# A change to a kernel

A Trainium2 kernel in Tile for eight cores. Each change is traced through the code before it is run; then its result is given, and at the end why.

## The inputs

From the reference program:

~~~python
kernel_name = 'mk_recurrent_d2_jaxref_r8_0e0e1d'
~~~

The reference program's inputs, by name, type and shape, before any split over the cores:

~~~text
L0_attn_x: bfloat16 [4, 1024, 128]
L0_attn_Wk: bfloat16 [128, 128]
L0_attn_Wq: bfloat16 [128, 128]
L0_attn_Wv: bfloat16 [128, 128]
L0_attn_Wa: bfloat16 [128, 128]
L0_attn_Wb: bfloat16 [128, 128]
L0_ffn_w1_w: bfloat16 [512, 128]
L0_ffn_w1_s: bfloat16 [512]
L0_ffn_w2_w: bfloat16 [512, 128]
L0_ffn_w2_s: bfloat16 [512]
L0_ffn_h1_w: bfloat16 [512, 512]
L0_ffn_h1_s: bfloat16 [512]
L0_ffn_h2_w: bfloat16 [512, 512]
L0_ffn_h2_s: bfloat16 [512]
L0_ffn_w3_w: bfloat16 [128, 512]
L0_ffn_w3_s: bfloat16 [128]
L1_attn_Wq: bfloat16 [128, 512]
L1_attn_bq: bfloat16 [512]
L1_attn_Wk: bfloat16 [128, 512]
L1_attn_bk: bfloat16 [512]
L1_attn_Wv: bfloat16 [128, 512]
L1_attn_bv: bfloat16 [512]
L1_attn_Wo: bfloat16 [512, 128]
L1_attn_bo: bfloat16 [128]
L1_attn_alpha: bfloat16 [8, 64]
L1_attn_aug_param: bfloat16 [1, 8, 64]
L1_attn_ln_scale: bfloat16 [128]
L1_attn_ln_bias: bfloat16 [128]
L1_ffn_W_qkv: bfloat16 [128, 384]
L1_ffn_b_qkv: bfloat16 [384]
L1_ffn_W_gate: bfloat16 [128, 8]
L1_ffn_b_gate: bfloat16 [8]
L1_ffn_W_experts: bfloat16 [8, 128, 128]
L1_ffn_b_experts: bfloat16 [8, 128]
~~~

## The kernel

This version passes the check below.

~~~python
from contextlib import ExitStack
import concourse.tile as tile
import concourse.bass as bass
from concourse import mybir
from concourse.libnrt import PhysicalAddress, get_dma_mask_from_physical, logical_to_physical_core_id
from concourse.kernels.custom_comms.operand import DstId, remote_transfer
AF = mybir.ActivationFunctionType
ALU = mybir.AluOpType
AX = mybir.AxisListType
ENG = mybir.EngineType
F32 = mybir.dt.float32
BF = mybir.dt.bfloat16
I32 = mybir.dt.int32
U32 = mybir.dt.uint32
UNSAFE = 4096.0 * 8.0
PIECES = ((0, 1), (2,), (3,))
def input_shard_spec():
    return {"L0_attn_x": (("core_a", "core_b"), "hbm", None)}
def kernel(tc, ins, outs):
    nc = tc.nc
    V, S, G, T = nc.vector, nc.scalar, nc.gpsimd, nc.tensor
    out = outs[0].rearrange("b s d -> (b s) d").rearrange("(r p) d -> p r d", p=128)
    x = ins["L0_attn_x"]
    def bc(ap, shape):
        return ap.to_broadcast(shape)
    with tc.sbuf_pool(name="cst", bufs=1) as cp, tc.sbuf_pool(name="wrk", bufs=2) as wp, \
            ExitStack() as l0x, tc.psum_pool(name="ps", bufs=3) as ps, \
            tc.psum_pool(name="pm", bufs=2) as pmp:
        def sb(name, shape, dt=BF):
            return cp.tile(shape, dt, name=name)
        l0p = l0x.enter_context(tc.sbuf_pool(name="l0", bufs=1))
        def sb0(name, shape, dt=BF):
            return l0p.tile(shape, dt, name=name)
        def psS():
            return ps.tile([128, 2, 512], F32, name="psS", tag="S")
        keep = [0]
        def psm(shape=(128, 512), dt=F32):
            pm = pmp.tile(list(shape), dt, name="psm", tag="m")
            for _ in range(keep[0]):
                T.matmul(pm[:], wz[:, 0:128], wz[:], start=True, stop=True)
            keep[0] = 0
            return pm
        def W(n, f, *a):
            def go():
                keep[0] = n
                f(*a)
            return go
        xin = sb("xin", [128, 4, 128])
        nc.sync.dma_start(out=xin[:], in_=x[0].rearrange("(t p) d -> p t d", t=4))
        wz = sb("wz", [128, 512])
        V.memset(wz[:], 0.0)
        eps0 = sb("eps0", [128, 1], F32)
        V.memset(eps0[:], 1e-5)
        junk = sb("junk", [128, 4], F32)
        def load(eng, name, shape, src, dt=BF, mk=sb):
            t = mk("w_" + name, shape, dt)
            eng.dma_start(out=t[:], in_=src)
            return t
        r4 = "(p c) i -> p c i"
        w1n = load(S, "w1", [128, 4, 128], ins["L0_ffn_w1_w"].rearrange(r4, c=4), mk=sb0)
        w2n = load(S, "w2", [128, 4, 128], ins["L0_ffn_w2_w"].rearrange(r4, c=4), mk=sb0)
        wq0 = load(nc.sync, "wq0", [128, 128], ins["L0_attn_Wq"][:, :], mk=sb0)
        wa0 = load(nc.sync, "wa0", [128, 128], ins["L0_attn_Wa"][:, :], mk=sb0)
        wk0 = load(nc.sync, "wk0", [128, 128], ins["L0_attn_Wk"][:, :], mk=sb0)
        wb0 = load(nc.sync, "wb0", [128, 128], ins["L0_attn_Wb"][:, :], mk=sb0)
        h1n = load(nc.sync, "h1", [128, 4, 512], ins["L0_ffn_h1_w"].rearrange(r4, c=4), mk=sb0)
        scb = sb("scb", [128, 5, 4])
        for k, nm in enumerate(["w1_s", "w2_s", "h1_s", "h2_s"]):
            nc.sync.dma_start(out=scb[:, k, :], in_=ins["L0_ffn_" + nm].rearrange("(p c) -> p c", c=4))
        wv0 = load(nc.sync, "wv0", [128, 128], ins["L0_attn_Wv"][:, :], mk=sb0)
        h2n = load(nc.sync, "h2", [128, 4, 512], ins["L0_ffn_h2_w"].rearrange(r4, c=4), mk=sb0)
        w3n = load(nc.sync, "w3", [128, 512], ins["L0_ffn_w3_w"][:, :], mk=sb0)
        nc.sync.dma_start(out=scb[:, 4, 0:1], in_=ins["L0_ffn_w3_s"].rearrange("(p c) -> p c", c=1))
        wqkv = load(nc.sync, "wqkv", [128, 384], ins["L1_ffn_W_qkv"][:, :])
        rows = sb("rows", [1, 640])
        R_BQKV, R_BG, R_BO = 0, 384, 512
        for off, src in [(R_BQKV, ins["L1_ffn_b_qkv"]), (R_BG, ins["L1_ffn_b_gate"]), (R_BO, ins["L1_attn_bo"])]:
            n = src.shape[0]
            nc.sync.dma_start(out=rows[0:1, off:off + n], in_=src[None, :])
        pcb = sb("pcb", [128, 5, 4])
        for k, src in enumerate([ins["L1_attn_bq"], ins["L1_attn_bk"], ins["L1_attn_bv"]]):
            nc.sync.dma_start(out=pcb[:, k, :], in_=src.rearrange("(p c) -> p c", c=4))
        nc.sync.dma_start(out=pcb[:, 3, :], in_=ins["L1_attn_alpha"].rearrange("h d -> (h d)").rearrange("(p c) -> p c", c=4))
        nc.sync.dma_start(out=pcb[:, 4, :], in_=ins["L1_attn_aug_param"].rearrange("o h d -> (o h d)").rearrange("(p c) -> p c", c=4))
        wq1 = load(nc.sync, "wq1", [128, 512], ins["L1_attn_Wq"][:, :])
        wk1 = load(nc.sync, "wk1", [128, 512], ins["L1_attn_Wk"][:, :])
        wv1 = load(nc.sync, "wv1", [128, 512], ins["L1_attn_Wv"][:, :])
        alb = sb("alb", [128, 512])
        nc.sync.dma_start(out=alb[:], in_=ins["L1_attn_alpha"].rearrange("h d -> (h d)")[None, :].to_broadcast([128, 512]))
        wg = load(nc.sync, "wg", [128, 8], ins["L1_ffn_W_gate"][:, :])
        we = load(nc.sync, "we", [128, 8, 128], ins["L1_ffn_W_experts"].rearrange("e d f -> d e f"))
        wo = load(nc.sync, "wo", [128, 4, 128], ins["L1_attn_Wo"].rearrange(r4, c=4))
        bexp = sb("bexp", [128, 128])
        G.memset(bexp[:].bitcast(F32), 0.0)
        nc.sync.dma_start(out=bexp[0:8, :], in_=ins["L1_ffn_b_experts"][:, :])
        lnb = sb("lnb", [128, 256])
        nc.sync.dma_start(out=lnb[:, 0:128], in_=ins["L1_attn_ln_scale"][None, :].to_broadcast([128, 128]))
        nc.sync.dma_start(out=lnb[:, 128:256], in_=ins["L1_attn_ln_bias"][None, :].to_broadcast([128, 128]))
        ident = sb("ident", [128, 128])
        G.memset(ident[:], 1.0)
        G.affine_select(out=ident[:], in_=ident[:], compare_op=ALU.is_equal, fill=0.0, base=0, pattern=[[-1, 128]], channel_multiplier=1)
        ones = sb("ones", [128, 128])
        G.memset(ones[:], 1.0)
        u = sb0("u", [128, 8, 129])
        G.memset(u[:, :, 128:129], 1.0)
        mhalf = sb("mhalf", [128, 4], F32)
        G.memset(mhalf[:], -0.5)
        zer4 = sb("zer4", [128, 4], F32)
        G.memset(zer4[:], 0.0)
        wpad = sb("wpad", [128, 2, 16, 32])
        G.memset(wpad[:].bitcast(F32), 0.0)
        brow = sb("brow", [1, 2, 16, 32])
        G.memset(brow[:].bitcast(F32), 0.0)
        vpad = sb("vpad", [128, 8, 16, 32])
        G.memset(vpad[:].bitcast(F32), 0.0)
        G.memset(vpad[:, :, :, 8:9], 1.0)
        ind = sb("ind", [128, 8])
        G.memset(ind[:], 0.125)
        G.affine_select(out=ind[:], in_=ind[:], compare_op=ALU.is_ge, fill=0.0, base=0, pattern=[[-16, 8]], channel_multiplier=1)
        G.affine_select(out=ind[:], in_=ind[:], compare_op=ALU.is_ge, fill=0.0, base=15, pattern=[[16, 8]], channel_multiplier=-1)
        indT = sb("indT", [128, 128])
        G.memset(indT[:], 1.0)
        G.affine_select(out=indT[:], in_=indT[:], compare_op=ALU.is_ge, fill=0.0, base=0, pattern=[[1, 128]], channel_multiplier=-16)
        G.affine_select(out=indT[:], in_=indT[:], compare_op=ALU.is_ge, fill=0.0, base=15, pattern=[[-1, 128]], channel_multiplier=16)
        sel = sb("sel", [128, 8, 128])
        G.memset(sel[:], 1.0)
        G.affine_select(out=sel[:], in_=sel[:], compare_op=ALU.is_equal, fill=0.0, base=0, pattern=[[-1, 8], [0, 128]], channel_multiplier=1)
        iota = sb("iota", [128, 4, 8], F32)
        G.iota(iota[:], pattern=[[0, 4], [1, 8]], base=0, channel_multiplier=0, allow_small_or_imprecise_dtypes=True)
        e0 = sb("e0", [128, 128])
        G.memset(e0[:].bitcast(F32), 0.0)
        G.memset(e0[0:1, :], 1.0)
        atcT = sb("atcT", [128, 2, 512])
        G.memset(atcT[:].bitcast(F32), 0.0)
        rowp = sb("rowp", [128, 264])
        G.memset(rowp[:].bitcast(F32), 0.0)
        zrow = sb("zrow", [128, 512])
        G.memset(zrow[:].bitcast(F32), 0.0)
        dpow = sb("dpow", [128, 4, 512])
        wv1s = sb("wv1s", [128, 512])
        woh = sb("woh", [128, 4, 128])
        lsb = sb("lsb", [128, 256], F32)
        peerN = sb("peerN", [128, 512])
        peerT = sb("peerT", [128, 512])
        sin = sb("sin", [128, 4], F32)
        gath = [sb(f"gath{i}", [128, 8, 4, 32 * len(gs)]) for i, gs in enumerate(PIECES)]
        def evac(eng, dst, src):
            if eng is V:
                V.tensor_copy(dst, src)
            else:
                S.copy(dst, src)
        def transp(dst, blocks, eng):
            pt = psm((128, len(blocks), 128), BF)
            for k, b in enumerate(blocks):
                T.transpose(pt[:, k, :], b, ident[:])
            evac(eng, dst, pt[:])
        with tc.collective(replica_groups=[list(range(8))], shared_outs=[peerN[:], peerT[:], sin[:]] + [t[:] for t in gath], sems=3 + len(PIECES)) as cc:
            sem_n, sem_x, sem_s = cc.sems[0:3]
            sem_g = cc.sems[3:]
            def arms(engines=(ENG.Pool,), n=128):
                for arm in tc.SwitchCoreId(list(engines), n=n):
                    r = arm.logical % 8
                    base = arm.logical % 128 - r
                    odd = arm.node_id_4 & 1 if n == 512 else 0
                    def to(k, arm=arm, base=base, odd=odd):
                        ph = logical_to_physical_core_id(base + k, odd, trn_type="TRN2")
                        pa = PhysicalAddress.from_phys(ph)
                        return [DstId(rid=arm.pa.rid, pnc=pa.pnc)], get_dma_mask_from_physical(arm.pa.phys % 128, ph)
                    yield r, to
            def swap(src, dst, sem):
                for r, to in arms():
                    d, m = to(r ^ 1)
                    cc.remote_dma_fused([remote_transfer(dst_ids=d, dma_engine_mask=m, remote_sem=sem.sem, src=src(r), dst=dst[:])])
                cc.wait_inc(sem, 16, acquire=[dst[:]])
            mx = ExitStack()
            mx.enter_context(tc.manual_schedule(engines={ENG.PE, ENG.Activation, ENG.DVE}))
            wt = psS()
            for k in range(6):
                T.matmul(wt[:, k % 2, :], wz[:, 0:128], wz[:], start=True, stop=True)
            S.activation(junk[:, 0:1], eps0[:], AF.Sqrt)
            def ln_stats(src, st, mv):
                for t in range(4):
                    V.bn_stats(st[:, t, :], src(t))
                for t in range(4):
                    V.bn_aggr(mv[:, t, :], st[:, t, :])
            def small(n):
                return sb("st" + n, [128, 4, 6], F32), sb("mv" + n, [128, 4, 2], F32), sb("rs" + n, [128, 4], F32), sb("nmr" + n, [128, 4], F32)
            xn0 = sb0("xn0", [128, 4, 128])
            xnT = sb("xnT", [128, 512])
            st, mv, rs, nmr = small("0")
            ln_stats(lambda t: xin[:, t, :], st, mv)
            S.activation(rs[:], mv[:, :, 1], AF.Sqrt, bias=eps0[:])
            V.reciprocal(rs[:], rs[:])
            for t in range(4):
                V.tensor_scalar(xn0[:, t, :], xin[:, t, :], mv[:, t, 0:1], rs[:, t:t + 1], ALU.subtract, ALU.mult)
            w1T = sb0("w1T", [128, 4, 128])
            w2T = sb0("w2T", [128, 4, 128])
            wbT = sb0("wbT", [128, 128])
            h1T = sb0("h1T", [128, 4, 512])
            h2T = sb0("h2T", [128, 4, 512])
            pw1 = ps.tile([128, 16, 128], BF, name="pw1", tag="S")
            pw2 = ps.tile([128, 16, 128], BF, name="pw2", tag="S")
            for c in range(4):
                T.transpose(pw1[:, c, :], w1n[:, c, :], ident[:])
            T.matmul(wt[:, 0, 0:128], wa0[:], wq0[:], start=True, stop=True)
            S.copy(w1T[:], pw1[:, 0:4, :])
            bT = sb0("bT", [128, 128])
            S.copy(bT[:], wt[:, 0, 0:128])
            S.activation(junk[:, 1:2], eps0[:], AF.Silu)
            for c in range(4):
                T.transpose(pw2[:, c, :], w2n[:, c, :], ident[:])
            T.matmul(wt[:, 1, 0:128], bT[:], wk0[:], start=True, stop=True)
            pm = psm((128, 4, 128), BF)
            for t in range(4):
                T.transpose(pm[:, t, :], xn0[:, t, :], ident[:])
            T.transpose(pw1[:, 4, :], wb0[:], ident[:])
            V.tensor_copy(w2T[:], pw2[:, 0:4, :])
            V.tensor_copy(xnT[:].rearrange("d (t p) -> d t p", t=4), pm[:])
            swap(lambda r: xnT[:], peerN, sem_n)
            amat = sb0("amat", [128, 128])
            S.copy(amat[:], wt[:, 1, 0:128])
            S.copy(wbT[:], pw1[:, 4, :])
            h0 = sb0("h0", [128, 4, 512])
            pas = {}
            def ffn1_mm(c):
                pas[c] = psS()
                T.matmul(pas[c][:, 0, :], w1T[:, c, :], xnT[:], start=True, stop=True)
                T.matmul(pas[c][:, 1, :], w2T[:, c, :], xnT[:], start=True, stop=True)
            sas = {}
            def ffn1_act(c):
                sas[c] = wp.tile([128, 512], F32, name="sa", tag="sa")
                S.activation(sas[c][:], pas[c][:, 0, :], AF.Silu, scale=scf[:, 0, c:c + 1])
            def ffn1_mul(c):
                V.scalar_tensor_tensor(h0[:, c, :], pas[c][:, 1, :], scf[:, 1, c:c + 1], sas[c][:], ALU.mult, ALU.mult)
            def wtr(wn, wT, c, eng):
                transp(wT[:, c, :].rearrange("p (o f) -> p o f", o=4), [wn[:, o, c::4] for o in range(4)], eng)
            scf = sb("scf", [128, 6, 4], F32)
            V.tensor_copy(scf[:, 0:4, :], scb[:, 0:4, :])
            w3sc = sb0("w3sc", [128, 1], F32)
            G.tensor_copy(w3sc[:], scb[:, 4, 0:1])
            wtr(h1n, h1T, 0, S)
            ffn1_mm(0)
            wtr(h1n, h1T, 1, V)
            ffn1_mm(1)
            ffn1_act(0)
            ffn1_mul(0)
            pt_ = psm()
            T.matmul(pt_[:], amat[:], xnT[:], start=True, stop=True)
            tT = sb0("tT", [128, 512])
            ffn1_act(1)
            wtr(h1n, h1T, 2, V)
            S.copy(tT[:], pt_[:])
            ffn1_mm(2)
            ffn1_mul(1)
            ffn1_act(2)
            ffn1_mul(2)
            ffn1_mm(3)
            ffn1_act(3)
            pm = psm()
            T.matmul(pm[:, 0:128], wv0[:], wbT[:], start=True, stop=True)
            wvb = sb0("wvb", [128, 128])
            S.copy(wvb[:], pm[:, 0:128])
            wtr(h1n, h1T, 3, S)
            S.activation(junk[:, 2:3], eps0[:], AF.Exp)
            pcf = sb("pcf", [128, 5, 4], F32)
            G.tensor_copy(pcf[:], pcb[:])
            dec = sb("dec", [128, 4], F32)
            S.activation(dec[:], pcf[:, 3, :], AF.Tanh, scale=0.5)
            halvesN = (xnT, peerN)
            es, prs = {}, []
            def score_mm(t):
                e = es[t] = psS()
                for j in range(2):
                    T.matmul(e[:, j, :], tT[:, t * 128:(t + 1) * 128], halvesN[j][:], start=True, stop=True)
            nms = {}
            def score_max(t):
                nms[t] = wp.tile([128, 1], F32, name="nm", tag="nm")
                V.tensor_reduce(nms[t][:], es[t][:].rearrange("p a b -> p (a b)"), AX.X, ALU.max, negate=True)
            def score_exp(t):
                pr = sb0(f"pr{t}", [128, 1024])
                S.activation(pr[:], es[t][:].rearrange("p a b -> p (a b)"), AF.Exp, bias=nms[t][:])
                prs.append(pr)
            def u_half(hh, eng):
                pm = psm((128, 4, 128))
                for t in range(4):
                    T.matmul(pm[:, t, :], halvesN[hh][:, t * 128:(t + 1) * 128], wvb[:], start=True, stop=True)
                evac(eng, u[:, hh * 4:hh * 4 + 4, 0:128], pm[:])
            hps = []
            def hidden_mm(pa, half):
                for j in range(2):
                    co = 2 * half + j
                    for c in range(4):
                        T.matmul(pa[:, j, :], h1T[:, c, co * 128:(co + 1) * 128], h0[:, c, :], start=(c == 0), stop=(c == 3))
            def hidden_act(h, pa, half, k):
                for j in range(2):
                    co = 2 * half + j
                    S.activation(h[:, co, :], pa[:, j, :], AF.Gelu, scale=scf[:, k, co:co + 1])
            hA = sb0("hA", [128, 4, 512])
            hB = sb0("hB", [128, 4, 512])
            sraw = sb0("sraw", [128, 4, 128], F32)
            prTs, prP, sos = {}, {}, {}
            def attn_T(t):
                prP[t] = psm((128, 8, 128), BF)
                for k in range(8):
                    T.transpose(prP[t][:, k, :], prs[t][:, k * 128:(k + 1) * 128], ident[:])
            def attn_ev(t):
                prTs[t] = sb0(f"prT{t}", [128, 8, 128])
                V.tensor_copy(prTs[t][:], prP[t][:])
            def attn_out(t):
                sos[t] = psm((128, 129))
                for k in range(8):
                    T.matmul(sos[t][:], prTs[t][:, k, :], u[:, k, :], start=(k == 0), stop=(k == 7))
            def attn_nrm(t):
                ri = wp.tile([128, 1], F32, name="ri", tag="ri")
                V.reciprocal(ri[:], sos[t][:, 128:129])
                V.tensor_scalar(sraw[:, t, :], sos[t][:, 0:128], ri[:], 0.5, ALU.mult, ALU.mult)
            score_mm(0)
            ffn1_mul(3)
            score_max(0)
            u_half(0, S)
            score_mm(1)
            score_exp(0)
            score_max(1)
            wtr(h2n, h2T, 0, V)
            pha = psS()
            hidden_mm(pha, 0)
            score_exp(1)
            omd = sb("omd", [128, 4], F32)
            G.tensor_scalar(omd[:], dec[:], -1.0, 1.0, ALU.mult, ALU.add)
            G.tensor_tensor(pcf[:, 2, :], pcf[:, 2, :], omd[:], ALU.mult)
            G.tensor_scalar(dec[:], dec[:], 0.5, 0.5, ALU.mult, ALU.add)
            haug = sb("haug", [128, 4], F32)
            G.tensor_scalar(haug[:], pcf[:, 4, :], 0.5, 0.0, ALU.mult, ALU.add)
            G.tensor_copy(rowp[0:1, 0:128], rows[0:1, R_BO:R_BO + 128])
            G.tensor_copy(rowp[0:1, 128:256], rows[0:1, 256:384])
            G.tensor_copy(rowp[0:1, 256:264], rows[0:1, R_BG:R_BG + 8])
            G.tensor_scalar(woh[:], wo[:], 0.5, None, ALU.mult)
            G.tensor_scalar(lsb[:], lnb[:], 0.5, None, ALU.mult)
            def mk_dpow(c):
                V.tensor_tensor_scan(dpow[:, c, :], bc(dec[:, c:c + 1], [128, 512]), zrow[:], 1.0, ALU.mult, ALU.add)
            score_mm(2)
            score_max(2)
            wtr(h2n, h2T, 1, V)
            u_half(1, S)
            score_exp(2)
            score_mm(3)
            score_max(3)
            score_exp(3)
            S.activation(junk[:, 3:4], eps0[:], AF.Gelu)
            wtr(h2n, h2T, 2, V)
            attn_T(0)
            attn_ev(0)
            mk_dpow(0)
            hidden_act(hA, pha, 0, 2)
            phb = psS()
            hidden_mm(phb, 1)
            hidden_act(hA, phb, 1, 2)
            wtr(h2n, h2T, 3, V)
            arow = sb0("arow", [128, 512], F32)
            S.activation(arow[:], alb[:], AF.Tanh, scale=-0.5)
            G.tensor_scalar(arow[:], arow[:], 1.0, None, ALU.add)
            G.tensor_tensor(wv1s[:], arow[:], wv1[:], ALU.mult)
            w3s = sb0("w3s", [128, 512])
            G.tensor_scalar(w3s[:], w3n[:], w3sc[:], None, ALU.mult)
            w3T = sb0("w3T", [128, 4, 128])
            attn_T(1)
            attn_ev(1)
            attn_out(0)
            mk_dpow(1)
            attn_nrm(0)
            pb = [psS(), psS()]
            def hb_mm(c):
                for co in range(4):
                    T.matmul(pb[co // 2][:, co % 2, :], h2T[:, c, co * 128:(co + 1) * 128], hA[:, c, :], start=(c == 0), stop=(c == 3))
            hb_mm(0)
            mk_dpow(2)
            attn_T(2)
            attn_ev(2)
            hb_mm(1)
            G.tensor_copy(wpad[:, :, :, 0:8], wqkv[:, 0:256].rearrange("p (s h d) -> p s h d", s=2, d=8))
            G.tensor_copy(brow[:, :, :, 0:8], rows[0:1, 0:256].rearrange("p (s h d) -> p s h d", s=2, d=8))
            G.memset(brow[:, 1, :, 8:9], 1.0)
            wsq = sb("wsq", [128, 256])
            G.tensor_tensor(wsq[:], wqkv[:, 0:256], wqkv[:, 0:256], ALU.mult)
            bsq = sb("bsq", [1, 256], F32)
            G.tensor_tensor(bsq[:], rows[0:1, 0:256], rows[0:1, 0:256], ALU.mult)
            pmp_ = psm()
            for k in range(8):
                T.matmul(pmp_[:, k:k + 1], brow[0:1].rearrange("p s h d -> p (s h d)")[:, k * 128:(k + 1) * 128], ones[0:1, 0:1], start=True, stop=True)
            T.matmul(pmp_[0:1, 256:512], ones[:, 0:1], wsq[:], start=True, stop=True)
            bpad = sb("bpad", [128, 8], F32)
            isq8 = 8.0 ** -0.5
            mrow = sb("mrow", [128, 3, 512], F32)
            nrm = sb("nrm", [1, 64], F32)
            flag = sb("flag", [1, 1], I32)
            bmx = sb("bmx", [1, 1], F32)
            V.tensor_copy(bpad[:], pmp_[:, 0:8])
            V.tensor_reduce(nrm[:, 32:64], bsq[:].rearrange("p (h d) -> p h d", d=8), AX.X, ALU.add)
            V.tensor_reduce(nrm[:, 0:32], pmp_[0:1, 256:512].rearrange("p (h d) -> p h d", d=8), AX.X, ALU.add)
            G.tensor_scalar(bpad[:, 0:4], bpad[:, 0:4], isq8, 0.0, ALU.mult, ALU.add)
            G.tensor_scalar(nrm[:, 0:32], nrm[:, 0:32], 162.0, 0.0, ALU.mult, ALU.add)
            G.tensor_scalar(nrm[:, 32:64], nrm[:, 32:64], 5.1, 0.0, ALU.mult, ALU.add)
            G.tensor_tensor(nrm[:, 0:32], nrm[:, 0:32], nrm[:, 32:64], ALU.add)
            G.tensor_tensor(nrm[:, 0:16], nrm[:, 0:16], nrm[:, 16:32], ALU.mult)
            G.tensor_copy(mrow[:], bc(bpad[:, 1:4][:, :, None], [128, 3, 512]))
            mk_dpow(3)
            hb_mm(2)
            hb_mm(3)
            attn_out(1)
            attn_nrm(1)
            attn_T(3)
            attn_ev(3)
            attn_out(2)
            attn_nrm(2)
            transp(w3T[:], [w3s[:, c::4] for c in range(4)], V)
            V.tensor_reduce(bmx[:], nrm[:, 0:16], AX.X, ALU.max)
            V.tensor_scalar(flag[:], bmx[:], UNSAFE, None, ALU.is_gt)
            hidden_act(hB, pb[0], 0, 3)
            hidden_act(hB, pb[1], 1, 3)
            attn_out(3)
            attn_nrm(3)
            gps = []
            for a_ in range(2):
                gps.append(psS()[:, 0, 0:256].rearrange("p (t d) -> p t d", t=2))
                for t in range(2):
                    tt = 2 * a_ + t
                    for c in range(4):
                        T.matmul(gps[a_][:, t, :], hB[:, c, tt * 128:(tt + 1) * 128], w3T[:, c, :], start=(c == 0), stop=(c == 3))
            unsafe = nc.values_load(flag[0:1, 0:1], engines=(ENG.PE, ENG.DVE), min_val=0, max_val=1)
            gth = sb0("gth", [128, 4, 128], F32)
            hsl = [slice(0, 2), slice(2, 4)]
            for a_ in range(2):
                S.activation(gth[:, hsl[a_], :], gps[a_], AF.Tanh, scale=0.5)
            S.activation(junk[:, 2:3], eps0[:], AF.Sqrt)
            wt = psS()
            for k in range(17):
                T.matmul(wt[:, 0, :], wz[:, 0:128], wz[:], start=True, stop=True)
            sg = sb0("sg", [128, 4, 128], F32)
            x1 = sb("x1", [128, 4, 128], F32)
            st1, mv1, rs1, nmr1 = small("1")
            def g_mul(a_):
                V.tensor_tensor(sg[:, hsl[a_], :], gps[a_], sraw[:, hsl[a_], :], ALU.mult)
            def g_act(a_):
                V.scalar_tensor_tensor(x1[:, hsl[a_], :], gth[:, hsl[a_], :], 1.0, sg[:, hsl[a_], :], ALU.add, ALU.mult)
            def g_add(a_):
                V.tensor_tensor(x1[:, hsl[a_], :], x1[:, hsl[a_], :], xin[:, hsl[a_], :], ALU.add)
            def g_bn(a_):
                for t in (2 * a_, 2 * a_ + 1):
                    V.bn_stats(st1[:, t, :], x1[:, t, :])
            g_mul(0)
            g_act(0)
            g_mul(1)
            g_add(0)
            g_act(1)
            g_bn(0)
            g_add(1)
            g_bn(1)
            for t in range(4):
                V.bn_aggr(mv1[:, t, :], st1[:, t, :])
            S.activation(rs1[:], mv1[:, :, 1], AF.Sqrt, bias=eps0[:])
            V.reciprocal(rs1[:], rs1[:])
            V.scalar_tensor_tensor(nmr1[:], mv1[:, :, 0], -1.0, rs1[:], ALU.mult, ALU.mult)
            xn1 = sb("xn1", [128, 4, 128])
            for t in range(4):
                if t < 3:
                    V.tensor_scalar(xn1[:, t, :], x1[:, t, :], mv1[:, t, 0:1], rs1[:, t:t + 1], ALU.subtract, ALU.mult)
                else:
                    S.activation(xn1[:, t, :], x1[:, t, :], AF.Identity, bias=nmr1[:, t:t + 1], scale=rs1[:, t:t + 1])
            S.activation(junk[:, 3:4], eps0[:], AF.Exp)
            pt = psm((128, 512), BF)
            for t in range(4):
                T.transpose(pt[:, t * 128:(t + 1) * 128], xn1[:, t, :], ident[:])
            xT = sb("xT", [128, 512])
            V.tensor_copy(xT[:], pt[:])
            swap(lambda r: xT[:], peerT, sem_x)
            qf = [sb(f"qf{g}", [128, 512]) for g in range(4)]
            kf = [sb(f"kf{g}", [128, 1024]) for g in range(4)]
            halves = (xT, peerT)
            def proj_q(g, eng=V):
                pm = psm()
                T.matmul(pm[:], wpad[:, 0, 4 * g:4 * g + 4, :], xT[:], start=True, stop=True)
                if eng is V:
                    V.scalar_tensor_tensor(qf[g][:], pm[:], isq8, mrow[:, g - 1, :], ALU.mult, ALU.add)
                else:
                    S.activation(qf[g][:], pm[:], AF.Identity, bias=bpad[:, g:g + 1], scale=isq8)
            def proj_k(g, hh):
                pm = psm()
                T.matmul(pm[:], wpad[:, 1, 4 * g:4 * g + 4, :], halves[hh][:], start=True, stop=True)
                V.tensor_scalar(kf[g][:, hh * 512:(hh + 1) * 512], pm[:], bpad[:, 4 + g:5 + g], None, ALU.add)
            def proj_v(hh):
                pm = psm()
                for t in range(4):
                    T.matmul(pm[:, t * 128:(t + 1) * 128], halves[hh][:, t * 128:(t + 1) * 128], wqkv[:, 256:384], start=True, stop=True)
                V.tensor_copy(vpad[:, hh * 4:hh * 4 + 4, :, 0:8], pm[:].rearrange("p (t h d) -> p t h d", t=4, d=8))
            def guard(gs):
                with tc.If(unsafe > 0):
                    mt = wp.tile([128, 4, 32], BF, name="mt", tag="mt")
                    V.memset(mt[:], 0.0)
                    for g in gs:
                        if g > 0:
                            proj_q(g)
                            proj_k(g, 0)
                        proj_k(g, 1)
                        for t in range(4):
                            tsl = slice(t * 128, (t + 1) * 128)
                            for hh in range(4):
                                e = psS()
                                for j in range(2):
                                    T.matmul(e[:, j, :], qf[g][32 * hh:32 * hh + 32, tsl], kf[g][32 * hh:32 * hh + 32, j * 512:(j + 1) * 512],
                                             start=True, stop=True, tile_position=(32 * hh, 0))
                                V.tensor_reduce(mt[:, hh, 8:9], e[:].rearrange("p a b -> p (a b)"), AX.X, ALU.max, negate=True)
                            nm = psm()
                            T.matmul(nm[:, 0:128], mt[:].rearrange("p a b -> p (a b)"), ident[:], start=True, stop=True)
                            dst = qf[0][:, tsl] if g == 0 else mrow[:, g - 1, tsl]
                            V.tensor_tensor(dst, dst, nm[:, 0:128], ALU.add)
            l0x.close()
            ppool = l0x.enter_context(tc.sbuf_pool(name="pp", bufs=22))
            s1 = sb("s1", [128, 4, 128], F32)
            moe = sb("moe", [128, 4, 128], F32)
            q1 = sb("q1", [128, 4, 512])
            qk = sb("qk", [128, 4, 512])
            th = sb("th", [128, 4, 512])
            vv = sb("vv", [128, 4, 512])
            stt = sb("stt", [128, 4, 512])
            y = sb("y", [128, 4, 512])
            wos = sb("wos", [128, 4, 128])
            ab = sb("ab", [128, 512])
            xs = [sb(f"xs{e}", [128, 512]) for e in range(8)]
            se = sb("se", [128, 4], F32)
            oT = [sb(f"oT{g}", [128, 512]) for g in range(4)]
            def st_q1(c):
                pm = psm()
                T.matmul(pm[:], wq1[:, c::4], xT[:], start=True, stop=True)
                V.tensor_scalar(q1[:, c, :], pm[:], pcf[:, 0, c:c + 1], None, ALU.add)
            def st_qk(c):
                pm = psm()
                T.matmul(pm[:], wk1[:, c::4], xT[:], start=True, stop=True)
                V.scalar_tensor_tensor(qk[:, c, :], pm[:], pcf[:, 1, c:c + 1], q1[:, c, :], ALU.add, ALU.mult)
            def st_th(c):
                S.activation(th[:, c, :], q1[:, c, :], AF.Tanh, scale=haug[:, c:c + 1])
                G.tensor_scalar(th[:, c, :], th[:, c, :], 1.0, None, ALU.add)
            ex = sb("ex", [128, 8, 8], F32)
            atg = sb("atg", [128, 8, 8])
            gate = sb("gate", [128, 4, 8], F32)
            atT, cT = atcT[:, 0, :], atcT[:, 1, :]
            def st_sc():
                sc = psm()[:, 0:64].rearrange("p (a b) -> p a b", a=8)
                for t in range(4):
                    for c in range(4):
                        T.matmul(sc[:, t, :], qk[:, c, t * 128:(t + 1) * 128], ind[:], start=(c == 0), stop=(c == 3))
                for t in range(4):
                    T.matmul(sc[:, 4 + t, :], e0[:], rowp[:, 256:264], start=True, stop=False)
                    T.matmul(sc[:, 4 + t, :], xT[:, t * 128:(t + 1) * 128], wg[:], start=False, stop=True)
                mx = wp.tile([128, 8], F32, name="mx8", tag="mx8")
                V.tensor_reduce(mx[:], sc, AX.X, ALU.max)
                V.tensor_tensor(ex[:], sc, bc(mx[:][:, :, None], [128, 8, 8]), ALU.subtract)
            def st_ex():
                S.activation(ex[:], ex[:], AF.Exp)
            def st_sm():
                mx = wp.tile([128, 8], F32, name="mx8", tag="mx8")
                V.tensor_reduce(mx[:], ex[:], AX.X, ALU.add)
                V.reciprocal(mx[:], mx[:])
                V.tensor_tensor(atg[:, 0:4, :], ex[:, 0:4, :], bc(mx[:, 0:4][:, :, None], [128, 4, 8]), ALU.mult)
                V.tensor_tensor(gate[:], ex[:, 4:8, :], bc(mx[:, 4:8][:, :, None], [128, 4, 8]), ALU.mult)
            def st_T8(h):
                pt = psm((8, 512), BF)
                for t in range(4):
                    T.transpose(pt[:, t * 128:(t + 1) * 128], atg[:, 4 * h + t, :], ident[:])
                V.tensor_copy(atcT[0:8, h, :], pt[:])
            def st_ab():
                pm = psm()
                T.matmul(pm[:], indT[:], atT, start=True, stop=True)
                V.tensor_copy(ab[:], pm[:])
            def st_vv(c):
                pm = psm()
                T.matmul(pm[:], wv1s[:, c::4], xT[:], start=True, stop=True)
                V.scalar_tensor_tensor(vv[:, c, :], pm[:], pcf[:, 2, c:c + 1], ab[:], ALU.add, ALU.mult)
            def st_pq(c):
                G.tensor_tensor(dpow[:, c, :], dpow[:, c, :], q1[:, c, :], ALU.mult)
            def st_scan(c):
                V.tensor_tensor_scan(stt[:, c, :], bc(dec[:, c:c + 1], [128, 512]), vv[:, c, :], 0.0, ALU.mult, ALU.add)
                G.tensor_copy(se[:, c:c + 1], stt[:, c, 511:512])
                G.tensor_tensor(y[:, c, :], stt[:, c, :], q1[:, c, :], ALU.mult)
                G.tensor_tensor(y[:, c, :], y[:, c, :], th[:, c, :], ALU.add)
            def st_send():
                swap(lambda r: (zer4 if r % 2 else se)[:], sin, sem_s)
            def st_wos():
                for c in range(4):
                    G.tensor_scalar(wos[:, c, :], woh[:, c, :], sin[:, c:c + 1], None, ALU.mult)
            top = sb("top", [128, 4, 8], F32)
            tix = sb("tix", [128, 4, 8], U32)
            def st_top(ts):
                for t in ts:
                    V.max(top[:, t, :], gate[:, t, :])
                for t in ts:
                    V.max_index(tix[:, t, :], top[:, t, :], gate[:, t, :])
                if 3 not in ts:
                    return
                tif = sb("tif", [128, 4, 2], F32)
                V.tensor_copy(tif[:], tix[:, :, 0:2])
                eq = sb("eq", [128, 2, 4, 8], F32)
                for k in range(2):
                    V.tensor_tensor(eq[:, k], iota[:], bc(tif[:, :, k:k + 1], [128, 4, 8]), ALU.is_equal)
                    G.tensor_tensor(eq[:, k], eq[:, k], bc(top[:, :, k:k + 1], [128, 4, 8]), ALU.mult)
                G.tensor_tensor(atg[:, 4:8, :], eq[:, 0], eq[:, 1], ALU.add)
            def st_xs(e):
                pm = psm()
                T.matmul(pm[:], sel[:, e, :], cT, start=True, stop=True)
                V.tensor_tensor(xs[e][:], pm[:], xT[:], ALU.mult)
            box = {}
            def st_moe(ts):
                if 0 in ts:
                    box["moe"] = psm((128, 4, 128))
                pm = box["moe"]
                for t in ts:
                    tsl = slice(t * 128, (t + 1) * 128)
                    T.matmul(pm[:, t, :], e0[:], rowp[:, 128:256], start=True, stop=False)
                    T.matmul(pm[:, t, :], cT[:, tsl], bexp[:], start=False, stop=False)
                    for e in range(8):
                        T.matmul(pm[:, t, :], xs[e][:, tsl], we[:, e, :], start=False, stop=(e == 7))
                if 3 in ts:
                    V.tensor_copy(moe[:], pm[:])
            st2, mv2, rs2, _ = small("2")
            def st_po(ts):
                if 0 in ts:
                    box["po"] = psm((128, 4, 128))
                po = box["po"]
                for t in ts:
                    tsl = slice(t * 128, (t + 1) * 128)
                    T.matmul(po[:, t, :], e0[:], rowp[:, 0:128], start=True, stop=False)
                    for c in range(4):
                        T.matmul(po[:, t, :], y[:, c, tsl], woh[:, c, :], start=False, stop=False)
                        T.matmul(po[:, t, :], dpow[:, c, tsl], wos[:, c, :], start=False, stop=(c == 3))
                for t in ts:
                    V.bn_stats(st2[:, t, :], po[:, t, :])
                    V.bn_aggr(mv2[:, t, :], st2[:, t, :])
                if 3 in ts:
                    V.tensor_scalar(rs2[:], mv2[:, :, 1], 1e-6, None, ALU.add)
                    G.tensor_tensor(rs2[:], rs2[:], mhalf[:], ALU.pow)
            def st_s1():
                for t in range(4):
                    V.tensor_scalar(s1[:, t, :], box["po"][:, t, :], mv2[:, t, 0:1], rs2[:, t:t + 1], ALU.subtract, ALU.mult)
                G.tensor_tensor(s1[:], s1[:], bc(lsb[:, 0:128][:, None, :], [128, 4, 128]), ALU.mult)
                G.tensor_tensor(s1[:], s1[:], bc(lsb[:, 128:256][:, None, :], [128, 4, 128]), ALU.add)
            fs = [sb(f"f{i}", [128, 4, 4 * len(gs), 8], F32) for i, gs in enumerate(PIECES)]
            tgs = [sb(f"tg{i}", [128, 4, 32 * len(gs)], F32) for i, gs in enumerate(PIECES)]
            xo = [sb(f"xo{i}", [128, 4, 32 * len(gs)]) for i, gs in enumerate(PIECES)]
            def fin_a(i):
                gs = PIECES[i]
                ng = len(gs)
                dsl = slice(32 * gs[0], 32 * (gs[-1] + 1))
                pt = psm((128, 4, 4 * ng, 32), BF)
                for t in range(4):
                    for k, g in enumerate(gs):
                        T.transpose(pt[:, t, 4 * k:4 * k + 4].rearrange("p a b -> p (a b)"), oT[g][:, t * 128:(t + 1) * 128], ident[:])
                ri = wp.tile([128, 4, 4 * ng], F32, name="ri16", tag=f"ri16_{ng}")
                V.reciprocal(ri[:], pt[:, :, :, 8])
                V.tensor_tensor(fs[i][:], pt[:, :, :, 0:8], bc(ri[:][:, :, :, None], [128, 4, 4 * ng, 8]), ALU.mult)
                ff = fs[i][:].rearrange("p t a b -> p t (a b)")
                V.tensor_tensor(ff, ff, moe[:, :, dsl], ALU.add)
            def fin_t(i):
                S.activation(tgs[i][:], fs[i][:].rearrange("p t a b -> p t (a b)"), AF.Tanh, scale=0.5)
            def fin_b(i):
                gs = PIECES[i]
                dsl = slice(32 * gs[0], 32 * (gs[-1] + 1))
                ff = fs[i][:].rearrange("p t a b -> p t (a b)")
                V.tensor_tensor(ff, ff, s1[:, :, dsl], ALU.mult)
                V.scalar_tensor_tensor(tgs[i][:], tgs[i][:], 1.0, ff, ALU.add, ALU.mult)
                V.tensor_tensor(xo[i][:], tgs[i][:], x1[:, :, dsl], ALU.add)
                for r, to in arms((ENG.Pool, ENG.SP), n=512):
                    d, m = to(0)
                    cc.remote_dma_fused([remote_transfer(dst_ids=d, dma_engine_mask=m, remote_sem=sem_g[i].sem,
                                                         src=xo[i][:], dst=gath[i][:, r])])
                    if r == 0:
                        cc.wait_inc(sem_g[i], 16 * 4 + 8 * 4, acquire=[gath[i][:]])
                        nc.sync.dma_start(out=out[:, :, dsl], in_=gath[i][:].rearrange("p r t d -> p (r t) d"))
            L = lambda f, *a: (lambda: f(*a))
            plan = {
                0: [W(1, proj_k, 0, 1), L(st_q1, 0)],
                1: [W(1, proj_v, 0), L(st_q1, 1), L(st_th, 0)],
                2: [L(guard, (2, 3)), W(1, st_qk, 0), L(st_q1, 2), L(st_th, 1)],
                3: [W(1, st_qk, 1), L(st_q1, 3), L(st_pq, 0)],
                4: [W(1, proj_q, 1), L(proj_k, 1, 0), L(st_th, 2)],
                5: [W(1, st_qk, 2), L(st_qk, 3), L(st_th, 3), L(st_pq, 1)],
                6: [W(1, st_sc), L(st_pq, 2)],
                7: [L(proj_v, 1), st_ex, L(st_pq, 3)],
                8: [L(proj_k, 1, 1), st_sm],
                9: [L(st_T8, 0), L(st_top, (0, 1))],
                10: [W(1, st_ab), L(st_top, (2, 3))],
                11: [W(1, st_vv, 0), L(st_vv, 1)],
                12: [W(1, st_vv, 2), L(st_vv, 3), L(proj_k, 2, 0)],
                13: [W(1, proj_q, 2), L(st_T8, 1), L(st_scan, 0)],
                14: [L(st_xs, 0), L(st_scan, 1)],
                15: [L(st_xs, 1), L(st_scan, 2)],
                16: [L(proj_k, 2, 1), L(st_scan, 3), st_send],
                17: [L(st_xs, 2)],
                18: [W(1, st_xs, 3), L(st_xs, 4)],
                19: [W(1, st_xs, 5), L(proj_k, 3, 0)],
                20: [W(1, proj_q, 3), L(st_xs, 6), st_wos],
                21: [W(1, proj_k, 3, 1), L(st_xs, 7)],
                22: [L(st_po, (0,))],
                23: [L(st_po, (1,))],
                24: [L(st_po, (2,))],
                25: [L(st_po, (3,))],
                26: [st_s1, L(st_moe, (0, 1))],
                27: [L(st_moe, (2, 3))],
                28: [L(fin_a, 0)],
                29: [L(fin_t, 0), L(fin_a, 1)],
                30: [L(fin_b, 0), L(fin_t, 1)],
                31: [L(fin_b, 1)],
            }
            pv_plan = {}
            for g in range(3):
                for i in range(4):
                    pv_plan[8 * g + 6 + i] = [8 * g + 2 * i, 8 * g + 2 * i + 1]
            pv_plan.update({28: [24, 25], 29: [26, 27, 28], 30: [29], 31: [30]})
            wins = [(g, k) for g in range(4) for k in range(8)]
            NW = len(wins)
            accs = {}
            def emit_qk(j):
                g, k = wins[j]
                s_ = [psS(), psS()]
                for hp in (1, 0):
                    for i in range(2):
                        hh = 2 * hp + i
                        T.matmul(s_[hp][:, i, :], kf[g][32 * hh:32 * hh + 32, k * 128:(k + 1) * 128], qf[g][32 * hh:32 * hh + 32, :],
                                 start=True, stop=True, tile_position=(32 * hh, 0))
                return s_
            def emit_pv(j, pp):
                g, k = wins[j]
                if g not in accs:
                    accs[g] = psm()
                for hh in range(4):
                    T.matmul(accs[g][32 * hh:32 * hh + 32, :], vpad[:, k, 4 * g + hh, :], pp[hh // 2][:, hh % 2, :], start=(k == 0), stop=(k == 7),
                             tile_position=(0, 32 * hh))
                if k == 7:
                    if g < 3:
                        V.tensor_copy(oT[g][:], accs[g][:])
                    else:
                        V.tensor_copy(oT[g][:, 0:256], accs[g][:, 0:256])
                        S.copy(oT[g][:, 256:512], accs[g][:, 256:512])
            def emit_exp(s_):
                p_ = ppool.tile([128, 2, 512], BF, name="p_", tag="p_")
                S.activation(p_[:], s_[:], AF.Exp)
                return p_
            proj_q(0, S)
            pm = psm()
            T.matmul(pm[:], wpad[:, 1, 0:4, :], xT[:], start=True, stop=True)
            for sl in (slice(0, 128), slice(128, 512)):
                V.tensor_scalar(kf[0][:, sl], pm[:, sl], bpad[:, 4:5], None, ALU.add)
            wt = psS()
            for k in range(2):
                T.matmul(wt[:, 0, :], wz[:, 0:128], wz[:], start=True, stop=True)
            guard((0, 1))
            cur = emit_qk(0)
            pps = {}
            for j in range(NW):
                p0 = emit_exp(cur[0])
                nxt = emit_qk(j + 1) if j + 1 < NW else None
                p1 = emit_exp(cur[1])
                pps[j] = (p0, p1)
                for w in pv_plan.get(j, ()):
                    emit_pv(w, pps.pop(w))
                for f in plan.get(j, ()):
                    f()
                cur = nxt
            emit_pv(NW - 1, pps.pop(NW - 1))
            fin_a(2)
            fin_t(2)
            fin_b(2)
            mx.close()
~~~

## The check

Each version is built for the chip and then run in the instruction-level simulator with its race detector on. The run must end, and the outputs must be finite and agree with the reference within bounds. A version can fail by a data race, a semaphore race, a deadlock, NaN or inf, wrong values, a read of memory that it has not written, or a refusal by the build. The simulator fills memory that was never written with NaN and refuses most reads of bytes that still belong to an earlier tile. Tile gives a tile its slot at its first write; tiles of one tag take their slots in the order in which the code first writes them, while other ready work may be reordered; a deadlock over slots is found when the kernel is built. The race detector takes semaphore waits and drains, with what follows from them, as order. Queue order serves between TensorE's matmuls and transposes, except in the row-tile case below; on another engine it does not order a compute instruction's write after an earlier compute instruction's read, whatever the distance. It also counts as data races, when nothing orders them, two engines on one PSUM bank and 32-partition quadrant, reads included; two matmuls from different row tiles of one tiling mode into one bank and quadrant; and two Pool instructions in which different Q7 cores both read or both write the same 16 partitions, the cores being counted from each operand's start partition. A wait on an engine's compute instruction covers its earlier compute instructions. Most reads of SBUF or PSUM bytes last written under another tensor's name are refused, padding included.

## Change 1, to the kernel above

~~~diff
--- before.py
+++ after.py
@@ -265,7 +265,6 @@
             pcf = sb("pcf", [128, 5, 4], F32)
             G.tensor_copy(pcf[:], pcb[:])
             dec = sb("dec", [128, 4], F32)
-            S.activation(dec[:], pcf[:, 3, :], AF.Tanh, scale=0.5)
             halvesN = (xnT, peerN)
             es, prs = {}, []
             def score_mm(t):
@@ -325,6 +324,13 @@
             pha = psS()
             hidden_mm(pha, 0)
             score_exp(1)
+            def mk_dpow(c):
+                V.tensor_tensor_scan(dpow[:, c, :], bc(dec[:, c:c + 1], [128, 512]), zrow[:], 1.0, ALU.mult, ALU.add)
+            score_mm(2)
+            score_max(2)
+            wtr(h2n, h2T, 1, V)
+            u_half(1, S)
+            S.activation(dec[:], pcf[:, 3, :], AF.Tanh, scale=0.5)
             omd = sb("omd", [128, 4], F32)
             G.tensor_scalar(omd[:], dec[:], -1.0, 1.0, ALU.mult, ALU.add)
             G.tensor_tensor(pcf[:, 2, :], pcf[:, 2, :], omd[:], ALU.mult)
@@ -336,12 +342,6 @@
             G.tensor_copy(rowp[0:1, 256:264], rows[0:1, R_BG:R_BG + 8])
             G.tensor_scalar(woh[:], wo[:], 0.5, None, ALU.mult)
             G.tensor_scalar(lsb[:], lnb[:], 0.5, None, ALU.mult)
-            def mk_dpow(c):
-                V.tensor_tensor_scan(dpow[:, c, :], bc(dec[:, c:c + 1], [128, 512]), zrow[:], 1.0, ALU.mult, ALU.add)
-            score_mm(2)
-            score_max(2)
-            wtr(h2n, h2T, 1, V)
-            u_half(1, S)
             score_exp(2)
             score_mm(3)
             score_max(3)
@@ -463,7 +463,7 @@
             xn1 = sb("xn1", [128, 4, 128])
             for t in range(4):
                 if t < 3:
-                    V.tensor_scalar(xn1[:, t, :], x1[:, t, :], mv1[:, t, 0:1], rs1[:, t:t + 1], ALU.subtract, ALU.mult)
+                    (G if t == 2 else V).tensor_scalar(xn1[:, t, :], x1[:, t, :], mv1[:, t, 0:1], rs1[:, t:t + 1], ALU.subtract, ALU.mult)
                 else:
                     S.activation(xn1[:, t, :], x1[:, t, :], AF.Identity, bias=nmr1[:, t:t + 1], scale=rs1[:, t:t + 1])
             S.activation(junk[:, 3:4], eps0[:], AF.Exp)
@@ -499,7 +499,7 @@
                     for g in gs:
                         if g > 0:
                             proj_q(g)
-                            proj_k(g, 0)
+                        proj_k(g, 0)
                         proj_k(g, 1)
                         for t in range(4):
                             tsl = slice(t * 128, (t + 1) * 128)
@@ -745,14 +745,16 @@
                 return p_
             proj_q(0, S)
             pm = psm()
-            T.matmul(pm[:], wpad[:, 1, 0:4, :], xT[:], start=True, stop=True)
-            for sl in (slice(0, 128), slice(128, 512)):
-                V.tensor_scalar(kf[0][:, sl], pm[:, sl], bpad[:, 4:5], None, ALU.add)
+            T.matmul(pm[:, 0:128], wpad[:, 1, 0:4, :], xT[:, 0:128], start=True, stop=True)
+            V.tensor_scalar(kf[0][:, 0:128], pm[:, 0:128], bpad[:, 4:5], None, ALU.add)
             wt = psS()
             for k in range(2):
                 T.matmul(wt[:, 0, :], wz[:, 0:128], wz[:], start=True, stop=True)
             guard((0, 1))
             cur = emit_qk(0)
+            pm = psm()
+            T.matmul(pm[:, 0:384], wpad[:, 1, 0:4, :], xT[:, 128:512], start=True, stop=True)
+            V.tensor_scalar(kf[0][:, 128:512], pm[:, 0:384], bpad[:, 4:5], None, ALU.add)
             pps = {}
             for j in range(NW):
                 p0 = emit_exp(cur[0])
~~~

### Trace

1. The diff, hunk by hunk.
 - Hunks 1–3: the ACT Tanh that writes `dec` [128,4] moves below `u_half(1, S)`. The Pool block reading `dec` (`omd`, `pcf[:, 2, :]`, `haug`, `rowp`, `woh`, `lsb`) moves with it, below `score_mm(2)` and `score_max(2)`.
 - Hunk 4: `xn1[:, 2, :]` is computed by Pool instead of VectorE.
 - Hunk 5: `proj_k(0, 0)` is now run inside the guard, writing `kf[0][:, 0:512]` through a tag "m" bank.
 - Hunk 6: the first K projection is split: 128 columns before the guard, 384 after `emit_qk(0)` through a second tag "m" tile.

2. Does anyone read `dec` before its moved write? The readers in printed order are `omd`, the in-place `G.tensor_scalar(dec[:], dec[:], 0.5, 0.5, ...)`, `mk_dpow(0)` after `attn_ev(0)`, then `mk_dpow(1)` to `mk_dpow(3)`, and `st_scan` later. All are traced after the Tanh. `pcf[:, 3, :]` is filled by `G.tensor_copy(pcf[:], pcb[:])` far above, and Pool later changes only `pcf[:, 2, :]`. The ACT-to-Pool and Pool-to-DVE edges are tracked on the tile. `def mk_dpow` only moves as a definition; its first call stays below it.

3. Can the move make a circular wait? ACT now runs the evacuation of `u_half(1, S)` before the Tanh, and that evacuation needs `peerN`, which the first `swap` acquires. That swap sends `xnT`, which depends on neither `dec` nor `omd`. Pool's `omd` therefore waits on ACT, ACT on the swap, and the swap on earlier transposes. The chain ends. `score_mm(2)` also precedes the Pool block but reads none of its outputs. `score_exp(2)` takes its slots as before.

4. Is the Pool instruction for t=2 legal? Its operands are `x1[:, 2, :]` (F32, SBUF), `mv1[:, 2, 0:1]` and `rs1[:, 2:3]` (both F32 SBUF scalars of 128 partitions), and a bf16 SBUF output. The Trainium skill bars Pool from PSUM, and none is used here. All operands start at partition 0, so each Q7 core keeps its own 16 partitions. V, Pool and ACT write disjoint columns of `xn1`. The writers of `x1`, `mv1` and `rs1` are on V, and Tile adds the cross-engine wait; the transpose of `xn1[:, 2, :]` waits on Pool. The second swap needs `xT`, hence this Pool op, and its remote DMA is traced later, so Pool has no loop.

5. Who writes `kf[0]` before each read? With the guard not taken: V writes columns 0–127; `emit_qk(0)` has wins[0]=(0,0) and reads columns 0–127 only. V then writes 128–511. In the first trip j=0, `emit_qk(1)` reads 128–255. At j=2, `emit_qk(3)` reads 384–511. At j=3, `emit_qk(4)` reads 512–639, filled by `proj_k(0, 1)` in plan 0. At j=6, k=7 reads 896–1023. Every byte is covered.

6. With the guard taken: g=0 needs columns 0–1023 for the maximum. `proj_k(0, 0)` writes 0–511 and `proj_k(0, 1)` writes 512–1023 before the loop over t. Columns 0–127 receive the same product and bias again; later 128–511 do too. `proj_q` is still skipped for g=0, so the correction added to `qf[0]` is not overwritten. For g=1,2,3 the calls are unchanged.

7. Is the new split sound in shape and offset? xT[:, 128:512] is 384 columns into `pm[:, 0:384]`, 1536 bytes of a 2048-byte bank, and V copies 0:384 to 128:512. The first piece uses 512 bytes. Nothing outside the written columns is read.

8. Do the tag "m" slots jam? There are two. proj_q's tile ends at ACT's read, the first K tile at V's read; the guard's group now has 13 psm tiles rather than 12, each read before the next pair. The new tile is read by V at once. `accs[0]` is first taken at j=6, so none is held here. Slot parity may differ, but reuse waits on the earlier reader's release.

9. Does the matmul after `emit_qk(0)` share a bank with row tiles? The four row-tiled matmuls write four separate banks of two tag "S" tiles; the new one writes tag "m". Row-tile conflict needs one bank, so it is absent. V's write of columns 128–511 does not overlap the columns PE reads in `emit_qk(0)`.

10. Weighing: no fault was followed to a failure. The riskiest new access is the guard's read of `kf[0][..., 128:512]`, now unfilled before the guard; `proj_k(0, 0)` inside the same branch closes it. A pass is the forecast.

Verdict before the run: it passes the check (chance of passing: 85 in 100).

### Result

The version passed the check.

## Why change 1 passed

A near version deadlocked:

~~~text
concourse.bass_interp.DeadlockException: Deadlock detected!
Tile psm_1032 (needed by I-1029, BassTileConditionalBlock from kernel.py::496) is waiting for a slot of tag 'm' of pool 'pm' (bufs=2); only 1 of that tag's slots is held (by psm_1023), but this control-flow block can't start until as many are free as its body uses.
If the tiles on a line above must be live at the same time, raise bufs= for their tag or give some of them another tag.
Core 0, ins I-1199, InstTensorScalarPtr from kernel.py::754 deadlocked waiting for instruction I-1070, InstMatmult from kernel.py::509 to complete in instruction I-1199
[cut]
~~~

From that version to this one:

~~~diff
--- before.py
+++ after.py
@@ -746,5 +746,5 @@
             proj_q(0, S)
             pm = psm()
-            T.matmul(pm[:], wpad[:, 1, 0:4, :], xT[:], start=True, stop=True)
+            T.matmul(pm[:, 0:128], wpad[:, 1, 0:4, :], xT[:, 0:128], start=True, stop=True)
             V.tensor_scalar(kf[0][:, 0:128], pm[:, 0:128], bpad[:, 4:5], None, ALU.add)
             wt = psS()
@@ -752,6 +752,8 @@
                 T.matmul(wt[:, 0, :], wz[:, 0:128], wz[:], start=True, stop=True)
             guard((0, 1))
-            V.tensor_scalar(kf[0][:, 128:512], pm[:, 128:512], bpad[:, 4:5], None, ALU.add)
             cur = emit_qk(0)
+            pm = psm()
+            T.matmul(pm[:, 0:384], wpad[:, 1, 0:4, :], xT[:, 128:512], start=True, stop=True)
+            V.tensor_scalar(kf[0][:, 128:512], pm[:, 0:384], bpad[:, 4:5], None, ALU.add)
             pps = {}
             for j in range(NW):
~~~

The place that could most easily have broken is the guard. A conditional block cannot start until as many slots of a tag are free as its body uses, a rule the message states. Tag 'm' has two slots (`bufs=2`).

The near version wrote all 512 columns of the K projection into one `pm` before `guard((0, 1))`. It left `V.tensor_scalar(kf[0][:, 128:512], pm[:, 128:512], ...)` after it, so one slot stayed held across the block, by psm_1023. The message says the block waits for a slot and the instruction from `kernel.py::754`, which by the hunk's line numbers is that late V read, waits for I-1070, from line 509: by the hunk headers this is the guard's score matmul, which reads the `kf[0]` columns that the late instruction overwrites. The slot waits for the read, the read for the block, and the block for the slot.

Here the first tile's only reader, `V.tensor_scalar(kf[0][:, 0:128], pm[:, 0:128], ...)`, stands before the guard, so nothing of tag 'm' is left held. The other 384 columns get a fresh `pm = psm()` after `emit_qk(0)`, which reads only columns 0 to 127. Inside the guard, `proj_k(0, 0)` fills `kf[0]` columns 0 to 511 before the maximum is taken, so the late fill is not missed.

On a chip. No chip run of this version is shown, and a pass in the simulator leaves that open.

The trace in hindsight. The forecast was right. Step 8 decided it: "the first K tile at V's read" is the fact that leaves tag 'm' free before the guard. It did not state that the block waits for its slots as a whole, the rule in the near version's message. Step 10 ranked the guard's read of `kf[0]` as riskiest; the near run shows the slot held across the guard was the closer danger. Steps 5 and 6 close the split's data order. Recounted: 12 psm tiles in `guard((0, 1))` before, 13 after, as step 8 says; 384 columns are 1536 bytes; `accs[0]` starts at j=6. One slip stands in step 4: the writers of `rs1` are not all on V, since `S.activation(rs1[:], mv1[:, :, 1], AF.Sqrt, bias=eps0[:])` on ACT writes it first; the last writer is `V.reciprocal`, so the step's conclusion holds. The result settles the doubts over slot parity and the Pool t=2 operand. Whether the guard's branch was taken is not shown.

To carry over. When work is split around a Tile conditional, check that no PSUM tile written before the block still has a reader after it that waits for the block, if the block's body needs all slots of that tag.
